# Moving the causal mask of the self-attention row maxima from VectorE into a PSUM accumulation on TensorE, with the constants it needs

A Trainium2 kernel in raw Bass, reviewed for correctness before it was run.

## The reference

~~~python
import numpy as np
import jax
import jax.numpy as jnp
def _softmax(x, axis=-1):
    return jax.nn.softmax(x, axis=axis)
def _gelu(x):
    return jax.nn.gelu(x, approximate=True)
def _silu(x):
    return jax.nn.silu(x)
def _sigmoid(x):
    return jax.nn.sigmoid(x)
def _layernorm(x, axis=-1, eps=1e-05):
    m = jnp.mean(x, axis=axis, keepdims=True)
    v = jnp.var(x, axis=axis, keepdims=True)
    return (x - m) / jnp.sqrt(v + eps)
def _scatter_add(tgt, idx, src, axis=0):
    return tgt.at[idx].add(src)
def _segment_sum(src, seg, n):
    return jax.ops.segment_sum(src, seg, n)
kernel_name = 'mk_decoder_preln_d1_seqx_r8_9c7a1d'
def setup_inputs(seed: int=0):
    np.random.seed(seed)
    _w = jnp.asarray
    def _rec_inputs():
        import jax
        import jax.numpy as jnp
        _rk = jax.random.key(seed)
        x = -0.0002928 + 1 * jax.random.normal(jax.random.fold_in(_rk, 1), (4, 512, 128), jnp.float32)
        _lenS = 512 - jax.random.randint(jax.random.fold_in(_rk, 7), (4,), 0, max(1, 512 // 4) + 1, jnp.int32)
        _lenS2 = 32 - jax.random.randint(jax.random.fold_in(_rk, 8), (4,), 0, max(1, 32 // 4) + 1, jnp.int32)
        _ctx_768P = jax.random.normal(jax.random.fold_in(_rk, 11), (4, 16, 96), jnp.float32)
        _ctx_768c = jax.random.dirichlet(jax.random.fold_in(_rk, 511), 0.3 * jnp.ones((16,), jnp.float32), (4, 32))
        _ctx_768t = jnp.einsum('bsk,bkd->bsd', _ctx_768c, _ctx_768P)
        _ctx_768t = _ctx_768t * jax.lax.rsqrt(jnp.mean(jnp.square(_ctx_768t)) + 1e-12) * 0.953939
        ctx_768 = 2.09791e-05 + 1.00001 * (_ctx_768t + 0.3 * jax.random.normal(jax.random.fold_in(_rk, 611), (4, 32, 96), jnp.float32))
        return (x, ctx_768)
    x, ctx_768 = _rec_inputs()
    def _L0_attn_setup():
        import jax, jax.numpy as jnp
        import numpy as np
        D_MODEL = 128
        N_HEADS = 16
        HEAD_DIM = D_MODEL // N_HEADS
        KV_LATENT = 32
        LN_EPS = 1e-05
        def apply_rope(x):
            b, h, t, d = x.shape
            half = d // 2
            pos = jnp.arange(t, dtype=x.dtype)[:, None]
            inv_freq = 1.0 / 10000.0 ** (jnp.arange(half, dtype=x.dtype) / half)
            angles = pos * inv_freq[None, :]
            sin = jnp.sin(angles)[None, None]
            cos = jnp.cos(angles)[None, None]
            x1, x2 = (x[..., :half], x[..., half:])
            return jnp.concatenate([x1 * cos - x2 * sin, x1 * sin + x2 * cos], axis=-1)
        key = jax.random.key(seed)
        ks = jax.random.split(key, 6)
        d, L = (D_MODEL, KV_LATENT)
        s = 1.0 / np.sqrt(d)
        sl = 1.0 / np.sqrt(L)
        return {'x': jax.random.normal(ks[0], (2, 256, d), dtype=jnp.float32), 'W_q': jax.random.uniform(ks[1], (d, d), jnp.float32, -s, s), 'W_dkv': jax.random.uniform(ks[2], (d, L), jnp.float32, -s, s), 'W_uk': jax.random.uniform(ks[3], (L, d), jnp.float32, -sl, sl), 'W_uv': jax.random.uniform(ks[4], (L, d), jnp.float32, -sl, sl), 'W_o': jax.random.uniform(ks[5], (d, d), jnp.float32, -s, s), 'ln_gamma': jnp.ones((L,), jnp.float32), 'ln_beta': jnp.zeros((L,), jnp.float32)}
    _L0_attn_all = _L0_attn_setup()
    _L0_attn_in = {k: v for k, v in _L0_attn_all.items() if k in ('W_q', 'W_dkv', 'W_uk', 'W_uv', 'W_o', 'ln_gamma', 'ln_beta')}
    del _L0_attn_all
    def _L0_xattn_setup():
        import jax, jax.numpy as jnp
        import numpy as np
        H = 8
        D = 64
        SCALE = D ** (-0.5)
        key = jax.random.key(seed)
        ks = jax.random.split(key, 7)
        B, Nq, Nkv = (2, 256, 256)
        Cq, Ck, I = (128, 96, H * D)
        return {'x': jax.random.normal(ks[0], (B, Nq, Cq), jnp.float32), 'context': jax.random.normal(ks[1], (B, Nkv, Ck), jnp.float32), 'Wq': jax.random.normal(ks[2], (Cq, I), jnp.float32) * Cq ** (-0.5), 'Wk': jax.random.normal(ks[3], (Ck, I), jnp.float32) * Ck ** (-0.5), 'Wv': jax.random.normal(ks[4], (Ck, I), jnp.float32) * Ck ** (-0.5), 'Wo': jax.random.normal(ks[5], (I, Cq), jnp.float32) * I ** (-0.5), 'bo': jnp.zeros((Cq,), jnp.float32)}
    _L0_xattn_all = _L0_xattn_setup()
    _L0_xattn_in = {k: v for k, v in _L0_xattn_all.items() if k in ('Wq', 'Wk', 'Wv', 'Wo', 'bo')}
    del _L0_xattn_all
    def _L0_ffn_setup():
        import jax, jax.numpy as jnp
        import numpy as np
        BLOCK = 16
        _GRID = jnp.array([0.0, 0.5, 1.0, 1.5, 2.0, 3.0, 4.0, 6.0], dtype=jnp.float32)
        _MID = jnp.array([0.25, 0.75, 1.25, 1.75, 2.5, 3.5, 5.0], dtype=jnp.float32)
        def fp4_quant_dequant(x):
            shape = x.shape
            xb = x.reshape(shape[:-1] + (shape[-1] // BLOCK, BLOCK))
            scale = jnp.max(jnp.abs(xb), axis=-1, keepdims=True) / 6.0
            scale = jnp.maximum(scale, jnp.float32(1e-12))
            xn = xb / scale
            idx = jnp.searchsorted(_MID, jnp.abs(xn))
            q = _GRID[idx] * jnp.sign(xn) * scale
            return q.reshape(shape)
        def fp4_linear(x, w):
            xq = fp4_quant_dequant(x)
            wq = fp4_quant_dequant(w)
            return jnp.einsum('bsk,nk->bsn', xq, wq)
        key = jax.random.key(seed)
        k1, k2, k3, k4 = jax.random.split(key, 4)
        H, I = (128, 352)
        x = jax.random.normal(k1, (4, 512, H), dtype=jnp.float32)
        w_gate = jax.random.normal(k2, (I, H), dtype=jnp.float32) * 0.02
        w_up = jax.random.normal(k3, (I, H), dtype=jnp.float32) * 0.02
        w_down = jax.random.normal(k4, (H, I), dtype=jnp.float32) * 0.02
        return {'x': x, 'w_gate': w_gate, 'w_up': w_up, 'w_down': w_down}
    _L0_ffn_all = _L0_ffn_setup()
    _L0_ffn_in = {k: v for k, v in _L0_ffn_all.items() if k in ('w_gate', 'w_up', 'w_down')}
    del _L0_ffn_all
    return {'x': x, 'ctx_768': ctx_768, 'L0_attn_W_q': _L0_attn_in['W_q'], 'L0_attn_W_dkv': _L0_attn_in['W_dkv'], 'L0_attn_W_uk': _L0_attn_in['W_uk'], 'L0_attn_W_uv': _L0_attn_in['W_uv'], 'L0_attn_W_o': _L0_attn_in['W_o'], 'L0_attn_ln_gamma': _L0_attn_in['ln_gamma'], 'L0_attn_ln_beta': _L0_attn_in['ln_beta'], 'L0_xattn_Wq': _L0_xattn_in['Wq'], 'L0_xattn_Wk': _L0_xattn_in['Wk'], 'L0_xattn_Wv': _L0_xattn_in['Wv'], 'L0_xattn_Wo': _L0_xattn_in['Wo'], 'L0_xattn_bo': _L0_xattn_in['bo'], 'L0_ffn_w_gate': _L0_ffn_in['w_gate'], 'L0_ffn_w_up': _L0_ffn_in['w_up'], 'L0_ffn_w_down': _L0_ffn_in['w_down']}
def reference(x, ctx_768, L0_attn_W_q, L0_attn_W_dkv, L0_attn_W_uk, L0_attn_W_uv, L0_attn_W_o, L0_attn_ln_gamma, L0_attn_ln_beta, L0_xattn_Wq, L0_xattn_Wk, L0_xattn_Wv, L0_xattn_Wo, L0_xattn_bo, L0_ffn_w_gate, L0_ffn_w_up, L0_ffn_w_down):
    import jax
    import jax.numpy as jnp
    def _L0_attn_ref(x, W_q, W_dkv, W_uk, W_uv, W_o, ln_gamma, ln_beta):
        import jax, jax.numpy as jnp
        import numpy as np
        D_MODEL = 128
        N_HEADS = 16
        HEAD_DIM = D_MODEL // N_HEADS
        KV_LATENT = 32
        LN_EPS = 1e-05
        def apply_rope(x):
            b, h, t, d = x.shape
            half = d // 2
            pos = jnp.arange(t, dtype=x.dtype)[:, None]
            inv_freq = 1.0 / 10000.0 ** (jnp.arange(half, dtype=x.dtype) / half)
            angles = pos * inv_freq[None, :]
            sin = jnp.sin(angles)[None, None]
            cos = jnp.cos(angles)[None, None]
            x1, x2 = (x[..., :half], x[..., half:])
            return jnp.concatenate([x1 * cos - x2 * sin, x1 * sin + x2 * cos], axis=-1)
        b, t, _ = x.shape
        q = (x @ W_q).reshape(b, t, N_HEADS, HEAD_DIM).transpose(0, 2, 1, 3)
        lat = x @ W_dkv
        mu = jnp.mean(lat, axis=-1, keepdims=True)
        var = jnp.mean(jnp.square(lat - mu), axis=-1, keepdims=True)
        lat = (lat - mu) * jax.lax.rsqrt(var + LN_EPS) * ln_gamma + ln_beta
        k = (lat @ W_uk).reshape(b, t, N_HEADS, HEAD_DIM).transpose(0, 2, 1, 3)
        v = (lat @ W_uv).reshape(b, t, N_HEADS, HEAD_DIM).transpose(0, 2, 1, 3)
        q = apply_rope(q)
        k = apply_rope(k)
        scores = jnp.einsum('bhqd,bhkd->bhqk', q, k) / jnp.sqrt(jnp.float32(HEAD_DIM))
        causal = jnp.tril(jnp.ones((t, t), dtype=bool))
        scores = jnp.where(causal[None, None], scores, -jnp.inf)
        attn = jax.nn.softmax(scores, axis=-1)
        out = jnp.einsum('bhqk,bhkd->bhqd', attn, v)
        out = out.transpose(0, 2, 1, 3).reshape(b, t, D_MODEL)
        return out @ W_o
    def _L0_xattn_ref(x, context, Wq, Wk, Wv, Wo, bo):
        import jax, jax.numpy as jnp
        import numpy as np
        H = 8
        D = 64
        SCALE = D ** (-0.5)
        B, Nq, _ = x.shape
        Nkv = context.shape[1]
        q = (x @ Wq).reshape(B, Nq, H, D)
        k = (context @ Wk).reshape(B, Nkv, H, D)
        v = (context @ Wv).reshape(B, Nkv, H, D)
        sim = jnp.einsum('bihd,bjhd->bhij', q, k) * SCALE
        attn = jax.nn.softmax(sim, axis=-1)
        out = jnp.einsum('bhij,bjhd->bihd', attn, v).reshape(B, Nq, H * D)
        return out @ Wo + bo
    def _L0_ffn_ref(x, w_gate, w_up, w_down):
        import jax, jax.numpy as jnp
        import numpy as np
        BLOCK = 16
        _GRID = jnp.array([0.0, 0.5, 1.0, 1.5, 2.0, 3.0, 4.0, 6.0], dtype=jnp.float32)
        _MID = jnp.array([0.25, 0.75, 1.25, 1.75, 2.5, 3.5, 5.0], dtype=jnp.float32)
        def fp4_quant_dequant(x):
            shape = x.shape
            xb = x.reshape(shape[:-1] + (shape[-1] // BLOCK, BLOCK))
            scale = jnp.max(jnp.abs(xb), axis=-1, keepdims=True) / 6.0
            scale = jnp.maximum(scale, jnp.float32(1e-12))
            xn = xb / scale
            idx = jnp.searchsorted(_MID, jnp.abs(xn))
            q = _GRID[idx] * jnp.sign(xn) * scale
            return q.reshape(shape)
        def fp4_linear(x, w):
            xq = fp4_quant_dequant(x)
            wq = fp4_quant_dequant(w)
            return jnp.einsum('bsk,nk->bsn', xq, wq)
        gate = fp4_linear(x, w_gate)
        y = fp4_linear(x, w_up)
        h = jax.nn.silu(gate) * y
        return fp4_linear(h, w_down)
    x = x + _L0_attn_ref(_layernorm(x, axis=-1), L0_attn_W_q, L0_attn_W_dkv, L0_attn_W_uk, L0_attn_W_uv, L0_attn_W_o, L0_attn_ln_gamma, L0_attn_ln_beta)
    x = x + _L0_xattn_ref(_layernorm(x, axis=-1), ctx_768, L0_xattn_Wq, L0_xattn_Wk, L0_xattn_Wv, L0_xattn_Wo, L0_xattn_bo)
    x = x + _L0_ffn_ref(_layernorm(x, axis=-1), L0_ffn_w_gate, L0_ffn_w_up, L0_ffn_w_down)
    return x
_drawn_inputs = setup_inputs
def setup_inputs(seed=0):
    import zlib
    import numpy as np
    out = dict(_drawn_inputs(seed))
    spreads = {'L0_attn_ln_gamma': (1.0, 0.6), 'L0_attn_ln_beta': (0.0, 0.1), 'L0_xattn_bo': (0.0, 0.1)}
    factors = {'L0_attn_W_q': 2.886,
     'L0_attn_W_uk': 2.991,
     'L0_ffn_w_gate': 6.585,
     'L0_ffn_w_up': 6.374,
     'L0_ffn_w_down': 6.398}
    for name, (base, spread) in spreads.items():
        noise = np.random.default_rng([zlib.crc32(name.encode()), seed]).standard_normal(out[name].shape)
        drawn = base * np.exp(spread * noise) if base else spread * noise
        out[name] = jnp.asarray(drawn.astype(out[name].dtype))
    for name, factor in factors.items():
        out[name] = (out[name] * factor).astype(out[name].dtype)
    return out
~~~

## The kernel before

This version passed the check below.

Parts that the change does not touch are left out, as marked.

~~~python
import concourse.bass as bass
from concourse import mybir
from contextlib import ExitStack
B, S, DM = 4, 512, 128
P = 128
NT = S // P
H, HD = 16, 8
LAT = 32
NG, GH = 4, 4
XH, XD, XK, CW = 8, 64, 32, 96
XI = XH * XD
FF = 352
BLK = 16
FFB = FF // BLK
WALL = 3 * P + 3 * P + FF
R = 4
RX = R + 1
G2 = 2
EPS = 1e-5
SCALE = float(HD) ** -0.5
XSCALE = float(XD) ** -0.5
ROUND = 1.5 * 2.0 ** 22
BIT_DOWN = 1.0 - 2.0 ** -24
GRID = 2.0 ** 22
SIXTH_UP = (1.0 + 2.0 ** -23) / 6.0
NEG = -1.0e30
SPLIT = 6 * HD
Q_PARTS = [(0, 3), (0, 2), (0, 1)]
K_PARTS = [(0, 0, 0), (1, 1), (2,)]
MX_BANK, PV_BANK = 4, 7
ORDERS = [[(0, 0), (0, 1), (1, 0), (1, 1), (2, 0), (2, 1), (3, 0), (3, 1)],
# ... lines 32 to 34 left out
SUBS = [(b, i, half) for b in range(B) for i, half in ORDERS[b]]
NSUB = len(SUBS)
HH = H // 2
NSTACK = 3
PAIRS = [1, 2, 4, 4]
def before(counts):
    return [sum(counts[:n]) for n in range(len(counts) + 1)]
MAXES = before([2 * PAIRS[i] for _, i, _ in SUBS])
SCORES = before([i + 1 for _, i, _ in SUBS])
FIRST_OF = [min(u for u, (_, _, half) in enumerate(SUBS) if SUBS[u][0] == b and half == h) for b in range(B) for h in range(2)]
LAST_OF = [max(u for u, (_, _, half) in enumerate(SUBS) if SUBS[u][0] == b and half == h) for b in range(B) for h in range(2)]
ROWS = sorted((max(u for u, sub in enumerate(SUBS) if sub[:2] == (b, t)) + 1, t) for b in range(B) for t in range(NT))
ROW_READY, ROW_TILE = [u for u, _ in ROWS], [t for _, t in ROWS]
T = 100
LAST = (B - 1) * NT
SPACE = RX * 3 * P + R * (6 * P + 3 * XH * XK + 3 * FF + 3 * P)
HALF = 64
TWO_MINUS_ONES = -(1.0 + 0xBF80 * 2.0 ** -23)
SUB_AT = [0, 20, 40, 80, 120, 180, 240, 320, 400, 480, 540, 620, 680, 720, 740, 780, 800, 880, 940, 980, 1060, 1080, 1140, 1180, 1200, 1280, 1360, 1420, 1480, 1520, 1560, 1580]
PAIR_AT = {0: [-105], 1: [-105, -85], 2: [-105, -90, -75, -60], 3: [-105, -85, -65, -45]}
MAX_AT = {0: [-104, -103], 1: [-104, -103, -84, -83], 2: [-104, -103, -89, -88, -74, -73, -59, -58], 3: [-104, -103, -84, -83, -64, -63, -44, -43]}
PARTS_AT = {0: [-82, -80], 1: [-62, -60], 2: [-42, -40], 3: [-22, -20]}
TURN_AT = {0: [-78], 1: [-58], 2: [-38], 3: [-18]}
NROWS_AT = {0: [-77], 1: [-57], 2: [-37], 3: [-17]}
PLACE_AT = {0: [-76], 1: [-56], 2: [-36], 3: [-16]}
SCORE_AT = {0: [0], 1: [0, 20], 2: [0, 20, 40], 3: [0, 20, 40, 60]}
EXP_AT = {0: [1], 1: [1, 21], 2: [1, 21, 41], 3: [1, 21, 41, 61]}
MASK_AT = {0: [4], 1: [4], 2: [4], 3: [4]}
VALUE_AT = {0: [30, 34, 40, 41, 42, 43], 1: [50, 54, 60, 61, 62, 63], 2: [70, 74, 80, 81, 82, 83], 3: [90, 94, 100, 101, 102, 103]}
PROJECT_AT = {"stats": 0, "mv": 1, "var": 2, "rstd": 3, "shift": 5, "xn": 20, "xnT_mm": 30, "xnT": 31, "lat_mm": 40, "lat": 41,
# ... lines 65 to 75 left out
ROW_AT = {"attT_mm": 20, "attT": 21, "o_mm": 40, "x1": 41, "stats2": 42, "mv2": 43, "var2": 50, "rstd2": 51, "xn2T_mm": 90, "xn2T": 91, "sim": 110, "xmax": 111, "xsh": 112, "xexp": 120, "xden": 130,
# ... lines 77 to 81 left out
ROW_AT_END = dict(ROW_AT)
ROW_FIRST = [66, 146, 266, 426, 646, 706, 806, 831, 1086, 1166, 1206, 1231, 1386, 1506, 1586, 1626]
SET_UP_AT = [-328, -318, -308, -298, -288, -278, -268, -258, -228, -218, -208]
WEIGHT_AT = {"va0": -415, "va1": -414, "sorted": -413, "clear": -400, "max": -340, "scale": -338, "recip": -336, "norm": -334,
             "exp": -300, "clamp": -298, "sum": -296, "round": -280, "dq": -278, "bias": -218, "centred": -216, "vwosum": -217}
START, END = -T * (NG + 1), T * (4 * B + 6)
def decoder_layer(nc, x, ctx_768, L0_attn_W_q, L0_attn_W_dkv, L0_attn_W_uk, L0_attn_W_uv, L0_attn_W_o,
# ... lines 89 to 91 left out
    ALU, ACT, AX = mybir.AluOpType, mybir.ActivationFunctionType, mybir.AxisListType
    parts_dram = nc.dram_tensor("parts_dram", (2, 6, H * HD, S), bf16).ap()
    ctx = ExitStack()
    with ctx:
        def sb(name, shape, dt=f32):
            return ctx.enter_context(nc.sbuf_tensor(name, shape, dt))
        def pb(name, cols=512, dt=f32):
            return ctx.enter_context(nc.psum_tensor(name, [P, cols], dt))
# ... lines 100 to 118 left out
        def sem(name):
            return ctx.enter_context(nc.semaphore(name))
# ... lines 121 to 128 left out
        beta = sb("beta", [LAT, 1])
        bo = sb("bo", [P, DM])
        cos = sb("cos", [P, S])
        sin = sb("sin", [P, S])
        context = early([B * XK, CW])
        contextT = early([CW, B * XK])
        kx = early([P, 2, XI // P, B * XK])
        vx = early([P, 2, XI // P, B * XK])
        xwqT = early([P, XI // P, DM])
        xwq = early([P, XI])
        xwk = early([CW, XI])
        xwv = early([CW, XI])
        wraw = early([P, WALL])
        wnorm = early([P, WALL])
        wexp = early([P, WALL])
        xwo = early([P, XI // P, DM])
        wqk = sb("wqk", [P, B, XH, XK])
        vwo = sb("vwo", [P, 2, B, DM])
        vwoc = sb("vwoc", [P, 2, B, DM])
        vwosum = sb("vwosum", [P, 2 * B])
        wscale = sb("wscale", [P, WALL // BLK])
        wrecip = sb("wrecip", [P, WALL // BLK])
        wguT = sb("wguT", [P, 2, FF])
        wdT = sb("wdT", [P, 3, DM])
        ident = sb("ident", [P, P])
        identb = sb("identb", [P, P], bf16)
        centre = sb("centre", [P, P])
        causal = sb("causal", [P, S], bf16)
        summed = sb("summed", [P, 2, S], bf16)
        warm = sb("warm", [P, NT])
        halfneg = sb("halfneg", [P, NT])
        xin = sb("xin", [P, B, NT, DM])
        stats1 = sb("stats1", [P, NT, 6])
        mv1 = sb("mv1", [P, NT, 2])
        rstd1 = sb("rstd1", [P, NT])
        shift1 = sb("shift1", [P, NT])
        var1 = sb("var1", [P, NT])
        xn = sb("xn", [P, NT, DM])
        xnT = sb("xnT", [P, S])
        lat = sb("lat", [P, NT, LAT])
        statsl = sb("statsl", [P, NT, 6])
        mvl = sb("mvl", [P, NT, 2])
        rstdl = sb("rstdl", [P, NT])
        shiftl = sb("shiftl", [P, NT])
        varl = sb("varl", [P, NT])
        latn = sb("latn", [P, NT, LAT])
        latT = sb("latT", [P, S])
        turned = sb("turned", [P, 2, 2, S])
        roped, rest = turned[:, :, 0, :], turned[:, :, 1, :]
        parts = sb("parts", [P, 2, 3, S], bf16)
        qs = sb("qs", [P, NSTACK * HH // 2, S], bf16)
        ks = sb("ks", [P, NSTACK * HH // 2, S], bf16)
        va = sb("va", [P, NT, H, 32])
        rmax = sb("rmax", [P, G2, 2, HH // 2])
        nparts = sb("nparts", [P, G2, 2, 2, HH // 2], bf16)
        nrows = sb("nrows", [2 * HH, G2, P], bf16)
        probs = [sb(f"probs{i}", [P, NT, HH, P]) for i in range(G2)]
        oT = sb("oT", [P, G2, 2 * P])
        rsum = sb("rsum", [P, G2, HH])
        att = sb("att", [P, G2, NT, H, HD])
        attT = late([P, R, P])
        x1 = late([P, RX, DM])
# ... lines 191 to 223 left out
        stp = [st2[:, 0:512], st2[:, 512:1024]]
        mxp = [pb(f"mxp{i}") for i in range(3)]
        pvp = pb("pvp")
        misc = [pb(f"misc{i}") for i in range(2)]
        banks = misc + stp + mxp + [pvp]
        def bank_of(k, side):
            return side if k < B * NT - 2 else MX_BANK + k % 2
        names = """vwosum_d centred_d truex_d bias_d shift1_d shiftl_d centre_ready va_ready consts_ready ones_ready cross_ready zeros_ready attn_w_loaded ffn_w_loaded xattn_w_loaded
            w_sorted w_max w_scale w_recip w_norm w_clamp w_exp w_sum w_round w_dq w_tr w_evac
            set_mm set_evac stats1_d mv1_d var1_d rstd1_d xn_d xnT_mm xnT_d lat_mm lat_d statsl_d mvl_d varl_d
            rstdl_d latn_d latT_mm latT_d rope_mm cos_d swapped_d turned_d roped_d high_d rest_d mid_d low_d v_mm va_d
            parts_stored0 parts_stored1 q_half0 q_half1 k_half0 k_half1
            mx_mm rmax_d nhigh_d nlow_d nrows_mm nrows_d nrows_placed0 nrows_placed1 st_mm probs_d masked_d pv_mm oT_d
            oTT_mm rsum_d att_d attT_mm attT_d o_mm x1_d stats2_d mv2_d var2_d rstd2_d xn2T_mm xn2T_d
            sim_mm xmax_d xsh_d xexp_d xden_d xrden_d xprob_d xprobT_mm xprobT_d xo_mm x2_d
# ... lines 239 to 289 left out
        def _(sp):
# ... lines 291 to 306 left out
            def load_stacks(b, half):
# ... lines 308 to 310 left out
                if b == 0:
                    wait(sp, "ones_ready", 2)
                for side, stack in ((0, qs), (1, ks)):
                    wait(sp, "parts_stored" + str(side), 48 * (b + 1))
                    src = parts_dram[side].rearrange("a (d h) n -> (a d) h n", h=H)
                    for r in range(2):
                        sp.dma_start(stack[HALF * r:HALF * r + SPLIT, stack_of(b, half):stack_of(b, half) + HH // 2, :],
                                     src[:, 8 * half + r:8 * half + 8:2, :])\
                            .then_inc(s[("q_half", "k_half")[side] + str(half)], 16)
            def place_max(u):
# ... lines 321 to 323 left out
                for r in range(2):
                    sp.dma_start(qs[HALF * r + SPLIT:HALF * r + SPLIT + 2, c:c + HH // 2, i * P:(i + 1) * P],
                                 nrows[HH * r:HH * r + HH, u % G2, :]).then_inc(s["nrows_placed" + str(u % 2)], 16)
            def store(k):
                wait(sp, "outr_d", k + 1)
# ... lines 329 to 345 left out
            sp.dma_start(wraw[:, 6 * P:WALL], L0_ffn_w_down).then_inc(s["ffn_w_loaded"], 16)
            for b in range(1, B):
                load_x(b)
            for tick in range(START, END):
                for n, _ in due_slots["place"].get(tick, ()):
                    place_max(n)
                for b, step in due_batches.get(tick, ()):
                    for side in range(2):
                        if step == f"store{side}":
                            store_parts(b, side)
                    for half in range(2):
                        if step == f"stacks{half}":
                            load_stacks(b, half)
                for k, step in due_rows.get(tick, ()):
                    if step == "out":
                        store(k)
            for t in range(NT):
                sp.wait_ge(stored[t], 16 * B)
        @block.gpsimd
        def _(pool):
            g = nc.gpsimd
            g.memset(wuk_in[:, :], 0.0)
            g.memset(wuv[:, :], 0.0)
            g.memset(wraw[:, :], 0.0).then_inc(s["zeros_ready"], 1)
            g.memset(halfneg[:, :], -0.5)
            g.memset(ident[:, :], 0.0)
            g.memset(identb[:, :], 0.0)
            g.memset(causal[:, :], 0.0).then_inc(s["consts_ready"], 1)
            pool.wait_ge(s["consts_ready"], 1)
            for m in (ident, identb):
                g.affine_select(out=m[:, :], in_=m[:, :], compare_op=ALU.not_equal, fill=1.0, base=0,
                                pattern=[[-1, P]], channel_multiplier=1)
            g.affine_select(out=causal[:, S - P:S], in_=causal[:, S - P:S], compare_op=ALU.is_ge, fill=NEG, base=0,
                            pattern=[[-1, P]], channel_multiplier=1)
            g.memset(latT[:, :], 0.0).then_inc(s["consts_ready"], 1)
            pool.wait_ge(s["consts_ready"], 2)
            g.tensor_scalar(centre[:, :], ident[:, :], 1.0 / DM, None, ALU.subtract).then_inc(s["centre_ready"], 1)
            def variance(mv, var, name, sl, n):
                wait(pool, "mv" + name, n + 1)
                g.tensor_scalar(var[:, sl], mv[:, sl, 1], EPS, None, ALU.add).then_inc(s["var" + name], 1)
            def deviation(var, rstd, name, sl, n):
                wait(pool, "var" + name, n + 1)
                g.tensor_tensor(rstd[:, sl], var[:, sl], halfneg[:, sl], ALU.pow).then_inc(s["rstd" + name], 1)
            def mask_probs(u):
                wait(pool, "probs_d", SCORES[u] + 1)
                m = probs[u % G2][:, SUBS[u][1], :, :]
                g.affine_select(out=m, in_=m, compare_op=ALU.is_ge, fill=0.0, base=0, pattern=[[0, HH], [1, P]],
                                channel_multiplier=-1).then_inc(s["masked_d"], 1)
            def max_low(u):
                pool.wait_ge(s["nhigh_d"], u + 1)
                g.tensor_tensor(nparts[:, u % G2, :, 1, :], rmax[:, u % G2, :, :], nparts[:, u % G2, :, 0, :], ALU.subtract)\
                    .then_inc(s["nlow_d"], 1)
            def round_off(norm, expo, sum_name, round_name, n):
                wait(pool, sum_name, n + 1)
                g.tensor_tensor(norm, norm, expo, ALU.subtract).then_inc(s[round_name], 1)
            def scale_back(norm, scale, dst, round_name, dq_name, n):
                wait(pool, round_name, n + 1)
                g.tensor_tensor(blocks(dst), blocks(norm), spread(scale, BLK), ALU.mult).then_inc(s[dq_name], 1)
            def row(k, step):
                r = k % R
                if step == "var2":
                    variance(mv2, var2, "2_d", slice(r, r + 1), k)
# ... lines 408 to 414 left out
                if step == "var3":
                    wait(pool, "mv3_d", k + 1)
                    g.tensor_scalar(var3[:, r:r + 1], mv3[:, r:r + 1], 1.0 / DM, EPS, ALU.mult, ALU.add)\
                        .then_inc(s["var3_d"], 1)
                if step == "rstd3":
# ... lines 420 to 501 left out
        def _(act):
            def copy(dst, src, scale=1.0):
                return nc.scalar.activation(dst, src, ACT.Copy, scale=scale)
            for dst, src in ((gamma[:, :], L0_attn_ln_gamma.rearrange("(p a) -> p a", a=1)),
# ... lines 506 to 522 left out
            def project(b, step):
# ... lines 524 to 539 left out
                if step == "latT":
                    act.wait_ge(s["latT_mm"], b + 1)
                    wait(act, "v_mm", b)
                    nc.scalar.activation(latT[0:LAT, :], misc[0][0:LAT, :], ACT.Identity, bias=beta[:, :],
                                         scale=gamma[:, :]).then_inc(s["latT_d"], 1)
                for side in range(2):
                    if step == f"swap{side}":
# ... lines 547 to 594 left out
            def max_high(u):
                act.wait_ge(s["rmax_d"], MAXES[u + 1])
                wait(act, "nrows_mm", u - 1)
                copy(nparts[:, u % G2, :, 0, :], rmax[:, u % G2, :, :]).then_inc(s["nhigh_d"], 1)
            def max_rows(u):
                act.wait_ge(s["nrows_mm"], u + 1)
                wait(act, "nrows_placed" + str(u % 2), 32 * (u // 2))
                copy(nrows[:, u % G2, :], banks[MX_BANK + 2][0:2 * HH, 0:P // 2].bitcast(bf16)).then_inc(s["nrows_d"], 1)
            def values_out(u):
                act.wait_ge(s["pv_mm"], u + 1)
                wait(act, "oTT_mm", u - 1)
                copy(oT[:, u % G2, :], pvp[:, 0:2 * P]).then_inc(s["oT_d"], 1)
            def row(k, step):
                r = k % R
# ... lines 609 to 648 left out
                if step == "expx":
                    act.wait_ge(s["normx_d"], k + 1)
                    wait(act, "roundx_d", k - R + 1)
                    nc.scalar.activation(expx[:, r, :], normx[:, r, :], ACT.Abs, scale=GRID).then_inc(s["expx_d"], 1)
                if step == "exph":
                    act.wait_ge(s["normh_d"], k + 1)
                    wait(act, "roundh_d", k - R + 1)
                    nc.scalar.activation(exph[:, r, :], tanh[:, r, :], ACT.Abs, scale=GRID).then_inc(s["exph_d"], 1)
                if step == "tanh":
                    act.wait_ge(s["gate_mm"], k + 1)
# ... lines 659 to 661 left out
                if step == "dqhT":
# ... lines 663 to 665 left out
                    copy(dqhT[0:FF - 2 * P, r, 2 * P:3 * P], banks[bank_of(k, 1)][0:FF - 2 * P, 2 * P:3 * P])\
                        .then_inc(s["dqhT_d"], 1)
            act.wait_ge(s["consts_ready"], 1)
            nc.scalar.activation(warm[:, :], halfneg[:, :], ACT.Exp)
            copy(ks[HALF + 32:P, :, :].rearrange("p c n -> p (c n)"),
                 halfneg[HALF + 32:P, 0:1].to_broadcast([32, NSTACK * HH // 2 * S]), 2.0).then_inc(s["ones_ready"], 1)
            act.wait_ge(s["attn_w_loaded"], 16 * 9)
            act.wait_ge(s["consts_ready"], 2)
            for tick in range(START, END):
                for n, i in due_slots["exp"].get(tick, ()):
# ... lines 676 to 693 left out
        def _(dve):
# ... lines 695 to 704 left out
            def norm_rows(src, dst, mv, rstd, name, tiles, n, done, places=None):
# ... lines 706 to 709 left out
                last.then_inc(s[done], 1)
            def block_max(src, scale, max_name):
                v.tensor_reduce(scale, blocks(src), axis=AX.X, op=ALU.max, apply_absolute_value=True)\
                    .then_inc(s[max_name], 1)
            def block_scale(scale, max_name, scale_name, n):
                wait(dve, max_name, n + 1)
                v.tensor_scalar(scale, scale, SIXTH_UP, 1e-12, ALU.mult, ALU.max).then_inc(s[scale_name], 1)
            def block_recip(scale, recip, scale_name, recip_name, n):
                wait(dve, scale_name, n + 1)
                v.reciprocal(recip, scale).then_inc(s[recip_name], 1)
            def exponent(norm, expo, norm_name, exp_name, n):
                wait(dve, norm_name, n + 1)
                v.tensor_scalar(expo.bitcast(i32), norm.bitcast(i32), 0x7F800000, None, ALU.bitwise_and)\
                    .then_inc(s[exp_name], 1)
            def rounding(expo, exp_name, clamp_name, n):
                wait(dve, exp_name, n + 1)
                v.tensor_scalar(expo, expo, 1.0, ROUND, ALU.max, ALU.mult).then_inc(s[clamp_name], 1)
            def add_rounding(norm, expo, clamp_name, sum_name, n):
                wait(dve, clamp_name, n + 1)
                v.scalar_tensor_tensor(norm, norm, BIT_DOWN, expo, ALU.mult, ALU.add).then_inc(s[sum_name], 1)
            def to_grid(norm, size, size_name, done, n):
                wait(dve, size_name, n + 1)
                v.scalar_tensor_tensor(norm, size, ROUND, norm, ALU.max, ALU.subtract).then_inc(s[done], 1)
            def turn_cos(b, side):
                n = 2 * b + side
# ... lines 735 to 785 left out
            def weights(step):
                if step == "vwosum":
                    dve.wait_ge(s["bias_d"], 2)
                    v.tensor_reduce(vwosum[:, :], vwo[:, :, :, :].rearrange("p c b n -> p (c b) n"), axis=AX.X, op=ALU.add)\
                        .then_inc(s["vwosum_d"], 1)
                if step == "va0":
                    v.memset(va[:, :, :, :], 0.0).then_inc(s["va_ready"], 1)
                if step == "va1":
                    dve.wait_ge(s["va_ready"], 1)
                    v.memset(va[:, :, :, HD:HD + 1], 1.0).then_inc(s["va_ready"], 1)
                if step == "sorted":
                    dve.wait_ge(s["attn_w_loaded"], 16 * 9)
                    sorted_weights()
                if step == "max":
                    dve.wait_ge(s["ffn_w_loaded"], 16 * 5)
                    block_max(wraw[:, :], wscale[:, :], "w_max")
                if step == "scale":
                    block_scale(wscale[:, :], "w_max", "w_scale", 0)
                if step == "recip":
                    block_recip(wscale[:, :], wrecip[:, :], "w_scale", "w_recip", 0)
                if step == "exp":
                    exponent(wnorm[:, :], wexp[:, :], "w_norm", "w_exp", 0)
                if step == "clamp":
                    rounding(wexp[:, :], "w_exp", "w_clamp", 0)
                if step == "sum":
                    add_rounding(wnorm[:, :], wexp[:, :], "w_clamp", "w_sum", 0)
            def max_unit(u, m):
                dve.wait_ge(s["mx_mm"], MAXES[u] + m + 1)
                if m == 0:
                    wait(dve, "nlow_d", u - 1)
                i = SUBS[u][1]
                w, k, n = P * (i + 1), HH // 2 // PAIRS[i], MAXES[u] + m
                wait(dve, "rmax_d", n - 1)
                for e in range(k):
                    c = m // 2 * k + e
                    last = v.tensor_tensor_reduce(out=summed[:, n % 2, e * w:(e + 1) * w],
                                                  in0=mxp[n % 3][:, e * w:(e + 1) * w], in1=causal[:, S - w:S],
                                                  scale=1.0, scalar=NEG, op0=ALU.add, op1=ALU.max,
                                                  accum_out=rmax[:, u % G2, m % 2, c:c + 1])
                last.then_inc(s["rmax_d"], 1)
            def sum_recip(u):
                dve.wait_ge(s["oTT_mm"], u + 1)
                o = pvp[:, 0:2 * P].rearrange("p (r h c) -> p r h c", r=2, c=32)
                v.reciprocal(rsum[:, u % G2, :].rearrange("p (r h) -> p r h", r=2), o[:, :, :, HD])\
                    .then_inc(s["rsum_d"], 1)
            def normalise(u):
                b, i, half = SUBS[u]
                dve.wait_ge(s["rsum_d"], u + 1)
                wait(dve, "attT_mm", NT * (b - 1))
                o = pvp[:, 0:2 * P].rearrange("p (r h c) -> p r h c", r=2, c=32)
                total = rsum[:, u % G2, :].rearrange("p (r h) -> p r h", r=2).unsqueeze(3)
                v.tensor_tensor(att[:, b % G2, i, HH * half:HH * half + HH, :].rearrange("p (h r) d -> p r h d", r=2),
                                o[:, :, :, 0:HD], total.to_broadcast([P, 2, HH // 2, HD]), ALU.mult)\
                    .then_inc(s["att_d"], 1)
            def row(k, step):
                r = k % R
                sim = banks[bank_of(k, 0)][:, 0:XH * XK].rearrange("p (h k) -> p h k", k=XK)
                if step == "stats2":
                    dve.wait_ge(s["x1_d"], k + 1)
                    row_stats(x1, stats2, "2_d", [r], k, [k % RX])
                if step == "mv2":
                    row_moments(stats2, mv2, "2_d", [r], k)
                if step == "xmax":
                    dve.wait_ge(s["sim_mm"], k + 1)
                    v.tensor_reduce(xmax[:, r, :], sim, axis=AX.X, op=ALU.max).then_inc(s["xmax_d"], 1)
                if step == "xsh":
                    dve.wait_ge(s["xmax_d"], k + 1)
# ... lines 853 to 855 left out
                if step == "xden":
                    dve.wait_ge(s["xexp_d"], k + 1)
                    v.tensor_reduce(xden[:, r, :], xexp[:, r, :, :], axis=AX.X, op=ALU.add).then_inc(s["xden_d"], 1)
                if step == "xrden":
                    dve.wait_ge(s["xden_d"], k + 1)
# ... lines 861 to 874 left out
                if step == "gated":
                    dve.wait_ge(s["tanh_d"], k + 1)
                    v.scalar_tensor_tensor(gated[:, r, :], tanh[:, r, :], 1.0, banks[bank_of(k, 1)][:, 0:FF], ALU.add,
                                           ALU.mult).then_inc(s["gated_d"], 1)
                if step == "hid":
# ... lines 880 to 893 left out
                if step == "roundh":
                    to_grid(tanh[:, r, :], exph[:, r, :], "sumh_d", "roundh_d", k)
            v.memset(ks[32:HALF, :, :].rearrange("p c n -> p (c n)").bitcast(f32), TWO_MINUS_ONES)                .then_inc(s["ones_ready"], 1)
            for tick in range(START, END):
                for n, i in due_slots["value"].get(tick, ()):
# ... lines 899 to 911 left out
        def _(pe):
# ... lines 913 to 919 left out
            def project(b, step):
# ... lines 921 to 926 left out
                if step == "lat_mm":
# ... lines 928 to 931 left out
                    for t in range(NT):
                        last = mm(m[:, t * LAT:(t + 1) * LAT], xnT[:, t * P:(t + 1) * P], wdkv[:, :],
                                  start=True, stop=True)
                    last.then_inc(s["lat_mm"], 1)
                if step == "latT_mm":
# ... lines 937 to 941 left out
                for side in range(2):
                    if step == f"rope{side}":
# ... lines 944 to 946 left out
                        if side == 1:
                            pe.wait_ge(s["latT_d"], b + 1)
                        mm(m[:, :], (wq, wuk)[side][:, :], (xnT, latT)[side][:, :], start=True, stop=True)\
                            .then_inc(s["rope_mm"], 1)
                if step == "values":
                    values_in(b)
            def values_in(b):
                pe.wait_ge(s["latT_d"], b + 1)
                m = claim(0, "va_d", b + 1)
                for t in range(NT):
                    last = mm(m[:, t * P:(t + 1) * P], latT[:, t * P:(t + 1) * P], wuv[:, :], start=True, stop=True)
                last.then_inc(s["v_mm"], 1)
            def set_up(step):
# ... lines 960 to 969 left out
                elif step in (1, 2):
                    for c in range(XI // P):
                        last = mm(m[:, c * P:(c + 1) * P], (xwk, xwv)[step - 1][:, c * P:(c + 1) * P],
                                  contextT[:, :], start=True, stop=True)
                elif step == 3:
                    for c in range(XI // P):
                        last = mm(m[:, c * P:(c + 1) * P], xwq[:, c * P:(c + 1) * P], centre[:, :], start=True, stop=True)
                elif step in (4, 5):
                    for i in range(4):
                        h = 4 * (step - 4) + i
                        last = mm(m[:, i * P:(i + 1) * P], xwqT[:, h // 2, :], kx[:, h % 2, h // 2, :],
                                  start=True, stop=True)
                elif step in (6, 7):
                    for b in range(B):
                        for i in range(4):
                            h = 4 * (step - 6) + i
                            last = mm(m[32 * i:32 * i + 32, b * P:(b + 1) * P],
                                      vx[:, h % 2, h // 2, b * XK:(b + 1) * XK], xwo[:, h // 2, :],
                                      start=True, stop=True, tile_position=(0, 32 * i))
                elif step in (8, 9):
                    for c in range(3):
                        w = min(P, FF - c * P)
                        at = (3 * (step - 8) + c) * P
                        last = tr(m[:, c * P:c * P + w], wraw[0:w, at:at + P], ident[0:w, 0:w])
                else:
                    for c in range(3):
                        w = min(P, FF - c * P)
                        last = tr(m[0:w, c * P:(c + 1) * P], wraw[:, 6 * P + c * P:6 * P + c * P + w], ident[:, :])
                last.then_inc(s["set_mm"], 1)
            def max_pair(u, p):
                b, i, half = SUBS[u]
                if p == 0 and u == FIRST_OF[2 * b + half]:
                    pe.wait_ge(s["k_half" + str(half)], 32 * (b + 1))
                    pe.wait_ge(s["q_half" + str(half)], 32 * (b + 1))
                w, k = P * (i + 1), HH // 2 // PAIRS[i]
                units = [claim(MX_BANK + n % 3, "rmax_d", n + 1) for n in (MAXES[u] + 2 * p, MAXES[u] + 2 * p + 1)]
                for e in range(k):
                    c = stack_of(b, half) + p * k + e
                    for r in range(2):
                        rows = slice(HALF * r, HALF * r + SPLIT)
                        last = mm(units[r][:, e * w:(e + 1) * w], qs[rows, c, i * P:(i + 1) * P], ks[rows, c, 0:w],
                                  start=True, stop=True)
                        if e == k - 1:
                            last.then_inc(s["mx_mm"], 1)
            def max_rows(u):
                pe.wait_ge(s["nlow_d"], u + 1)
                m = claim(MX_BANK + 2, "nrows_d", u + 1)[0:2 * HH, 0:P // 2].bitcast(bf16)
                tr(m[:, :], nparts[:, u % G2, :, :, :].rearrange("p r a h -> p (r a h)"), identb[:, :])\
                    .then_inc(s["nrows_mm"], 1)
            def score_unit(u, n):
                if n == 0:
                    pe.wait_ge(s["nrows_placed" + str(u % 2)], 32 * (u // 2 + 1))
                wait(pe, "probs_d", SCORES[u] + n)
                b, i, half = SUBS[u]
                j = key_tile(u, n)
                for h in range(HH // 2):
                    c = stack_of(b, half) + h
                    for r in range(2):
                        rows = slice(HALF * r, HALF * r + SPLIT + 2)
                        last = mm(stp[r][:, h * P:(h + 1) * P], ks[rows, c, j * P:(j + 1) * P],
                                  qs[rows, c, i * P:(i + 1) * P], start=True, stop=True)
                last.then_inc(s["st_mm"], 1)
            def values(u, r):
                b, i, half = SUBS[u]
                if r == 0:
                    pe.wait_ge(s["masked_d"], u + 1)
                    pe.wait_ge(s["probs_d"], SCORES[u + 1])
                    pe.wait_ge(s["va_d"], b + 1)
                    claim(PV_BANK, "oT_d", u + 1)
                for j in range(i + 1):
                    for h in range(HH // 2):
                        last = mm(pvp[32 * h:32 * h + 32, r * P:(r + 1) * P], va[:, j, HH * half + 2 * h + r, :],
                                  probs[u % G2][:, j, HH // 2 * r + h, :], start=(j == 0), stop=(j == i),
                                  tile_position=(0, 32 * h))
                if r == 1:
                    last.then_inc(s["pv_mm"], 1)
            def values_turned(u):
                pe.wait_ge(s["oT_d"], u + 1)
                m = claim(PV_BANK, "att_d", u + 1)
                for r in range(2):
                    last = tr(m[:, r * P:(r + 1) * P], oT[:, u % G2, r * P:(r + 1) * P], ident[:, :])
                last.then_inc(s["oTT_mm"], 1)
            def row(k, step):
                r, b, t = k % R, k // NT, ROW_TILE[k]
                if step == "attT_mm":
                    pe.wait_ge(s["att_d"], ROW_READY[k])
                    m = claim(bank_of(k, 0), "attT_d", k + 1)
                    tr(m[:, 0:P], att[:, b % G2, t, :, :].rearrange("p h d -> p (h d)"), ident[:, :])\
                        .then_inc(s["attT_mm"], 1)
                if step == "o_mm":
                    pe.wait_ge(s["attT_d"], k + 1)
                    m = claim(bank_of(k, 0), "x1_d", k + 1)
                    mm(m[:, 0:DM], ident[:, :], xin[:, b, t, :], start=True, stop=False)
                    mm(m[:, 0:DM], attT[:, r, :], wo[:, :], start=False, stop=True).then_inc(s["o_mm"], 1)
                if step == "xn2T_mm":
                    pe.wait_ge(s["x1_d"], k + 1)
                    m = claim(bank_of(k, 0), "xn2T_d", k + 1)
                    tr(m[:, 0:P], x1[:, k % RX, :], ident[:, :]).then_inc(s["xn2T_mm"], 1)
                if step == "sim":
                    pe.wait_ge(s["xn2T_d"], k + 1)
                    m = claim(bank_of(k, 0), "xsh_d", k + 1)
                    mm(m[:, 0:XH * XK], xn2T[:, r, :], wqk[:, b, :, :].rearrange("p h k -> p (h k)"),
                       start=True, stop=True).then_inc(s["sim_mm"], 1)
                if step == "xprobT_mm":
                    pe.wait_ge(s["xprob_d"], k + 1)
# ... lines 1075 to 1078 left out
                if step == "xo":
# ... lines 1080 to 1082 left out
                    m = claim(bank_of(k, 0), "x2_d", k + 1)
                    mm(m[:, 0:DM], xn2T[:, r, :], centre[:, :], start=True, stop=False)
                    for c in range(2):
                        last = mm(m[:, 0:DM], xprobT[:, k % RX, c * P:(c + 1) * P], vwoc[:, c, b, :],
                                  start=False, stop=(c == 1))
                    last.then_inc(s["xo_mm"], 1)
                if step == "dqxT_mm":
# ... lines 1090 to 1092 left out
                if step == "gate":
                    pe.wait_ge(s["dqxT_d"], k + 1)
                    m = claim(bank_of(k, 1), "gated_d", k + 1)
                    mm(m[:, 0:FF], dqxT[:, r, :], wguT[:, 0, :], start=True, stop=True).then_inc(s["gate_mm"], 1)
                if step == "up":
                    m = claim(bank_of(k, 1), "hid_d", k + 1)
                    mm(m[:, 0:FF], dqxT[:, r, :], wguT[:, 1, :], start=True, stop=True).then_inc(s["up_mm"], 1)
                if step == "dqhT_mm":
                    pe.wait_ge(s["dqh_d"], k + 1)
# ... lines 1102 to 1106 left out
                if step == "down":
# ... lines 1108 to 1116 left out
                    last.then_inc(s["down_mm"], 1)
            pe.wait_ge(s["consts_ready"], 2)
            for tick in range(START, END):
                for n, i in due_slots["score"].get(tick, ()):
# ... lines 1121 to 1136 left out
_INS = ['x', 'ctx_768', 'L0_attn_W_q', 'L0_attn_W_dkv', 'L0_attn_W_uk', 'L0_attn_W_uv', 'L0_attn_W_o',
# ... lines 1138 to 1147 left out
def kernel(**inputs):
# ... lines 1149 to 1155 left out
    for name, a in [(n, inputs[n]) for n in _INS] + [("rope_cos", cos), ("rope_sin", sin)]:
        a = _np.ascontiguousarray(a)
        arrays[f"in_{name}"] = a
        args[name] = nc.dram_tensor(f"in_{name}", a.shape, _mybir.dt.from_np(a.dtype), kind="ExternalInput").ap()
    args["out0"] = nc.dram_tensor("out_0", (B, S, DM), _mybir.dt.float32, kind="ExternalOutput").ap()
# ... lines 1161 to 1164 left out
~~~

## The change

The row maxima of causal self-attention were taken by one `tensor_tensor_reduce` per head that added the mask and reduced in one pass, with a scratch output `summed`. The new version adds the mask on TensorE: an identity matmul with `causal` as moving operand accumulates onto the diagonal block of every head in the bank. VectorE then needs a single plain `tensor_reduce` per unit, and `summed` with its reuse wait goes away. `causal` becomes one triangular block repeated for up to four heads, and the GpSimd constant set-up is shortened to match.

~~~diff
--- before.py
+++ after.py
@@ -152,10 +152,9 @@
         wdT = sb("wdT", [P, 3, DM])
         ident = sb("ident", [P, P])
         identb = sb("identb", [P, P], bf16)
         centre = sb("centre", [P, P])
-        causal = sb("causal", [P, S], bf16)
-        summed = sb("summed", [P, 2, S], bf16)
+        causal = sb("causal", [P, HH // 2, P], bf16)
         warm = sb("warm", [P, NT])
         halfneg = sb("halfneg", [P, NT])
         xin = sb("xin", [P, B, NT, DM])
         stats1 = sb("stats1", [P, NT, 6])
@@ -369,16 +368,15 @@
             g.memset(wraw[:, :], 0.0).then_inc(s["zeros_ready"], 1)
             g.memset(halfneg[:, :], -0.5)
             g.memset(ident[:, :], 0.0)
             g.memset(identb[:, :], 0.0)
-            g.memset(causal[:, :], 0.0).then_inc(s["consts_ready"], 1)
+            g.memset(causal[:, :, :], 0.0).then_inc(s["consts_ready"], 1)
             pool.wait_ge(s["consts_ready"], 1)
             for m in (ident, identb):
                 g.affine_select(out=m[:, :], in_=m[:, :], compare_op=ALU.not_equal, fill=1.0, base=0,
                                 pattern=[[-1, P]], channel_multiplier=1)
-            g.affine_select(out=causal[:, S - P:S], in_=causal[:, S - P:S], compare_op=ALU.is_ge, fill=NEG, base=0,
-                            pattern=[[-1, P]], channel_multiplier=1)
-            g.memset(latT[:, :], 0.0).then_inc(s["consts_ready"], 1)
+            g.affine_select(out=causal[:, :, :], in_=causal[:, :, :], compare_op=ALU.is_ge, fill=NEG, base=0,
+                            pattern=[[0, HH // 2], [-1, P]], channel_multiplier=1).then_inc(s["consts_ready"], 1)
             pool.wait_ge(s["consts_ready"], 2)
             g.tensor_scalar(centre[:, :], ident[:, :], 1.0 / DM, None, ALU.subtract).then_inc(s["centre_ready"], 1)
             def variance(mv, var, name, sl, n):
                 wait(pool, "mv" + name, n + 1)
@@ -814,16 +812,12 @@
                 if m == 0:
                     wait(dve, "nlow_d", u - 1)
                 i = SUBS[u][1]
                 w, k, n = P * (i + 1), HH // 2 // PAIRS[i], MAXES[u] + m
-                wait(dve, "rmax_d", n - 1)
-                for e in range(k):
-                    c = m // 2 * k + e
-                    last = v.tensor_tensor_reduce(out=summed[:, n % 2, e * w:(e + 1) * w],
-                                                  in0=mxp[n % 3][:, e * w:(e + 1) * w], in1=causal[:, S - w:S],
-                                                  scale=1.0, scalar=NEG, op0=ALU.add, op1=ALU.max,
-                                                  accum_out=rmax[:, u % G2, m % 2, c:c + 1])
-                last.then_inc(s["rmax_d"], 1)
+                c = m // 2 * k
+                v.tensor_reduce(rmax[:, u % G2, m % 2, c:c + k],
+                                mxp[n % 3][:, 0:k * w].rearrange("p (e w) -> p e w", w=w), axis=AX.X, op=ALU.max)\
+                    .then_inc(s["rmax_d"], 1)
             def sum_recip(u):
                 dve.wait_ge(s["oTT_mm"], u + 1)
                 o = pvp[:, 0:2 * P].rearrange("p (r h c) -> p r h c", r=2, c=32)
                 v.reciprocal(rsum[:, u % G2, :].rearrange("p (r h) -> p r h", r=2), o[:, :, :, HD])\
@@ -1006,12 +1000,13 @@
                 for e in range(k):
                     c = stack_of(b, half) + p * k + e
                     for r in range(2):
                         rows = slice(HALF * r, HALF * r + SPLIT)
-                        last = mm(units[r][:, e * w:(e + 1) * w], qs[rows, c, i * P:(i + 1) * P], ks[rows, c, 0:w],
-                                  start=True, stop=True)
-                        if e == k - 1:
-                            last.then_inc(s["mx_mm"], 1)
+                        mm(units[r][:, e * w:(e + 1) * w], qs[rows, c, i * P:(i + 1) * P], ks[rows, c, 0:w],
+                           start=True, stop=False)
+                for r in range(2):
+                    mm(units[r][:, 0:k * w].rearrange("p (e w) -> p e w", w=w)[:, :, w - P:w], identb[:, :],
+                       causal[:, 0:k, :], start=False, stop=True).then_inc(s["mx_mm"], 1)
             def max_rows(u):
                 pe.wait_ge(s["nlow_d"], u + 1)
                 m = claim(MX_BANK + 2, "nrows_d", u + 1)[0:2 * HH, 0:P // 2].bitcast(bf16)
                 tr(m[:, :], nparts[:, u % G2, :, :, :].rearrange("p r a h -> p (r a h)"), identb[:, :])\
~~~

## The check

The check is the build for the chip, then a run in the instruction-level simulator with its race detector on. The run must end, and the outputs must be finite and agree with the reference within bounds. The ways it can end:

A. it passes
B. a data race: two accesses to the same memory (SBUF, PSUM or DRAM) that nothing orders, a PSUM bank conflict among them
C. a semaphore race: a wait that different increments can meet, or an increment or clear that is not ordered with a wait and can change what the wait sees
D. deadlock or hang: instructions wait on each other for ever, whether the build finds the cycle, the simulator stops, or the run times out
E. NaN or inf turns up in an output or on the way
F. wrong values: finite, but they differ from the reference by more than the check allows
G. a read of memory that was never written or still holds another tile's data, or an access out of bounds
H. the build refuses the kernel: no space, an operand or instruction that the hardware rules do not allow, or a check of the builder such as low-precision accumulation
I. the chip stops the program with an error

## The review, before the run

**Semaphore counts.** `mx_mm` still rises by two per pair, r=0 then r=1, now from the two mask matmuls. `dve.wait_ge(s["mx_mm"], MAXES[u] + m + 1)` therefore still names the right unit. `rmax_d` rises once per unit, and the claims on `"rmax_d", n + 1` and the ACT wait on `MAXES[u + 1]` hold. The dropped `wait(dve, "rmax_d", n - 1)` protected only `summed`. Reuse of `rmax` is still guarded by `wait(dve, "nlow_d", u - 1)`.

**consts_ready.** The `causal` memset gives 1 and the `causal` select gives 2. PE, ACT and Pool waits on 2 can all be met. PE's wait covers `identb` and `causal`, since both are made on Pool before the second increment.

**Shapes.** k is 4, 2, 1, 1 and w is 128, 256, 384, 512, so k*w is at most 512 and fits one bank. The mask output is [P, k, P] and so is `causal[:, 0:k, :]`. The reduce writes k values at `c = m // 2 * k`, the same columns as before. Orientation is right: identity times `causal` keeps query on the partition and key on the free axis. -1e30 fits bf16 and 0 times it is finite. SBUF use falls.

**Accumulation bits.** Every head's matmul in a bank has `start=True`, and the mask comes after all of them with `start=False`. The Trainium skill's PSUM page says a `first_mm` clears the bits of the whole bank on the quadrants written, and a later matmul overwrites where a bit is clear.
- With k=4, only head e=3 still has its bits set. Heads 0 to 2 are replaced by the mask, so their row maximum becomes 0.
- With k=2, the diagonal block of e=0 is replaced, so its maximum becomes max(0, off-diagonal).
- With k=1 the sum is right.

This is a real defect, but the maximum is only the softmax shift and cancels in `normalise`. The scaled scores have a standard deviation near 4, so exp of an unshifted score stays far below fp32 overflow. Sums stay well above underflow. It may not show in the output, unless the simulator objects to overlapping open groups.

**The lost memset.** The old second increment rode on `g.memset(latT[:, :], 0.0)`. The change moves the increment to the `causal` select and deletes that memset. Nothing in the diff zeroes `latT` elsewhere.
- `latT` is `sb("latT", [P, S])`, a tensor of its own with 128 partitions. In the shown code its only other writer is `nc.scalar.activation(latT[0:LAT, :], ...)`, which covers partitions 0 to 31.
- The readers take all 128 partitions. `rope1` is `mm(m[:, :], (wq, wuk)[side][:, :], (xnT, latT)[side][:, :], ...)`. `values_in` uses `latT[:, t * P:(t + 1) * P]` as stationary operand against `wuv[:, :]`.
- The design relied on zero times zero: `wuk_in` and `wuv` are cleared, and so was `latT`. Now 96 of 128 contraction rows hold memory that nothing wrote, which the simulator fills with NaN. Zero weights do not help, because 0 times NaN is NaN.

Every element of K before rotary and of V for batch 0 becomes NaN, and the scores, `probs` and output follow. It also happens before the first `max_pair` can run, because the key stack is loaded from these projections. The `latT_d` waits order the 32 written rows only.

**Least trusted place:** the shortened Pool constant block, where `latT` lost its zeros. The root is a read of unwritten memory. This is raw Bass code with a NaN fill, so it should surface as NaN at the first product.

Chances: A 5%, B 2%, C 1%, D 1%, E 50%, F 4%, G 32%, H 4%, I 1%.

Forecast: E

## The result

The version read memory that it had not written, or went out of bounds.

~~~text
RuntimeError: Attempt to read data for sbuf tensor latT (id: 48) accessed memory that's partially uninitialized
~~~

## The repair

A later version passed the same check. Against the failing version:

~~~diff
--- before.py
+++ after.py
@@ -369,19 +369,20 @@
             g.memset(halfneg[:, :], -0.5)
             g.memset(ident[:, :], 0.0)
             g.memset(identb[:, :], 0.0)
             g.memset(causal[:, :, :], 0.0).then_inc(s["consts_ready"], 1)
             pool.wait_ge(s["consts_ready"], 1)
             for m in (ident, identb):
                 g.affine_select(out=m[:, :], in_=m[:, :], compare_op=ALU.not_equal, fill=1.0, base=0,
                                 pattern=[[-1, P]], channel_multiplier=1)
             g.affine_select(out=causal[:, :, :], in_=causal[:, :, :], compare_op=ALU.is_ge, fill=NEG, base=0,
-                            pattern=[[0, HH // 2], [-1, P]], channel_multiplier=1).then_inc(s["consts_ready"], 1)
+                            pattern=[[0, HH // 2], [-1, P]], channel_multiplier=1)
+            g.memset(latT[:, :], 0.0).then_inc(s["consts_ready"], 1)
             pool.wait_ge(s["consts_ready"], 2)
             g.tensor_scalar(centre[:, :], ident[:, :], 1.0 / DM, None, ALU.subtract).then_inc(s["centre_ready"], 1)
             def variance(mv, var, name, sl, n):
                 wait(pool, "mv" + name, n + 1)
                 g.tensor_scalar(var[:, sl], mv[:, sl, 1], EPS, None, ALU.add).then_inc(s["var" + name], 1)
             def deviation(var, rstd, name, sl, n):
                 wait(pool, "var" + name, n + 1)
                 g.tensor_tensor(rstd[:, sl], var[:, sl], halfneg[:, sl], ALU.pow).then_inc(s["rstd" + name], 1)
             def mask_probs(u):
@@ -996,19 +997,19 @@
                     pe.wait_ge(s["k_half" + str(half)], 32 * (b + 1))
                     pe.wait_ge(s["q_half" + str(half)], 32 * (b + 1))
                 w, k = P * (i + 1), HH // 2 // PAIRS[i]
                 units = [claim(MX_BANK + n % 3, "rmax_d", n + 1) for n in (MAXES[u] + 2 * p, MAXES[u] + 2 * p + 1)]
                 for e in range(k):
                     c = stack_of(b, half) + p * k + e
                     for r in range(2):
                         rows = slice(HALF * r, HALF * r + SPLIT)
                         mm(units[r][:, e * w:(e + 1) * w], qs[rows, c, i * P:(i + 1) * P], ks[rows, c, 0:w],
-                           start=True, stop=False)
+                           start=(e == 0), stop=False)
                 for r in range(2):
                     mm(units[r][:, 0:k * w].rearrange("p (e w) -> p e w", w=w)[:, :, w - P:w], identb[:, :],
                        causal[:, 0:k, :], start=False, stop=True).then_inc(s["mx_mm"], 1)
             def max_rows(u):
                 pe.wait_ge(s["nlow_d"], u + 1)
                 m = claim(MX_BANK + 2, "nrows_d", u + 1)[0:2 * HH, 0:P // 2].bitcast(bf16)
                 tr(m[:, :], nparts[:, u % G2, :, :, :].rearrange("p r a h -> p (r a h)"), identb[:, :])\
                     .then_inc(s["nrows_mm"], 1)
             def score_unit(u, n):
~~~

## Which parts matter

Each of these was run through the same check:

- only the part of the repair at lines 1005 to 1005 (from `start=True, stop=False)`) of the failing version: read memory that it had not written, or went out of bounds, as before

## Why

The fault is the lost clear of `latT`. Before the change, the second `consts_ready` increment rode on `g.memset(latT[:, :], 0.0).then_inc(s["consts_ready"], 1)`. The change hung that second increment on the `causal` select and dropped the whole memset line, although the memset also did work of its own.

`latT` has 128 partitions. In the code shown, the only remaining writer is `nc.scalar.activation(latT[0:LAT, :], misc[0][0:LAT, :], ACT.Identity, ...)`, with `LAT = 32`. So partitions 0 to 31 are written and partitions 32 to 127, 96 of 128, are not.

In the code shown, two matmul sites read all 128:
- the rotary projection for side 1, which takes `(xnT, latT)[side][:, :]` as moving operand;
- `values_in`, which takes `latT[:, t * P:(t + 1) * P]` as stationary operand.

Both wait for `latT_d`, which says that the 32 rows have been written and nothing about the other 96. The first such read for batch 0 meets written and unwritten rows together, and this matches "partially uninitialized" in the message. The message does not say which of the two sites it was, and the schedule table that would tell is cut.

No wait shows the loss. `consts_ready` still reaches 2, so every wait on it is met and the run proceeds to the read.

In the repair, `g.memset(latT[:, :], 0.0).then_inc(s["consts_ready"], 1)` comes back and the increment leaves the `causal` select. This is a cure: the 96 rows again hold zeros. With the rows of `wuk_in` and `wuv` that were cleared and not loaded, they add nothing to the contraction. The increment is on the memset again. ScalarE passes `act.wait_ge(s["consts_ready"], 2)` before its loop, so its write of rows 0 to 31 comes after the clear.

The other line, `start=(e == 0)`, does not remove this failure. Run alone, it gave the same result. It addresses a second defect. The Trainium skill's PSUM page says that a matmul which starts a group clears the written-bits of the whole bank on the quadrants it writes, and that a later accumulating matmul overwrites where the bit is clear. With `start=True` on every head, only the last head in a bank would keep its bits. At k=4 the mask would then replace heads 0 to 2, and at k=2 it would replace the diagonal block of head 0. With `start=(e == 0)`, later heads find clear bits, overwrite and set them, and the mask adds everywhere.

Whether this second defect would have failed the check is not settled. Restoring the memset alone was not run. The row maximum serves as the softmax shift, which divides out in `normalise`, so the outputs might agree without the second line. The failing run stopped at `latT`, so it shows nothing about the maxima.

## On a chip

Nothing shown says that a chip would refuse the read; it would multiply whatever the 96 rows held by the weights' cleared rows, which is harmless for finite leftovers and gives NaN if any is NaN or inf. This rests on the code and arithmetic, and nothing shown tells what those SBUF bytes would hold. The separate `start=True` fault would give wrong maxima with no error on trn2, by the Trainium skill's PSUM page.

## The review in hindsight

The review found the cause: it saw that the increment had moved, that the `latT` memset had gone, that 96 rows stayed unwritten and that both readers take 128 partitions. It chose E at 50% over G at 32%, so the letter was wrong.

The step that went wrong is "it should surface as NaN at the first product." It assumed that the simulator lets such a read through and that the fill is what shows. The tool stopped at the read, before any product of the unwritten rows. The review had itself written "The root is a read of unwritten memory", which is the earlier of the two events and is what G names. The code alone does not show how the tool reports such a read, but the order of events favoured G.

Its account of the written-bits with `start=True` agrees with the line that the repair changes, and no run contradicts its view that the defect might not show in the output.

## What to carry to other kernels

When a change moves a semaphore increment from one instruction to another and drops the first, check what the dropped instruction wrote, not only whether the count still works out. For a buffer padded to 128 partitions, set the rows its writers cover against the rows its readers take; zero weights do not excuse a read of rows never written. When several outputs in one PSUM bank, on the same partitions and in disjoint columns, receive a joint accumulating matmul, check that no matmul after the first there starts a group until the joint matmul is done.
